# A change to a kernel

A Trainium2 kernel in raw Bass for eight cores. Each change is traced through the code before it is run; then its result is given, and at the end why.

## The inputs

From the reference program:

~~~python
kernel_name = 'mk_seq_postln_d1_jaxref_1024_578cf6'
def setup_inputs(seed: int = 0):
    np.random.seed(seed)
    _w = jnp.asarray
    def _L0_attn_setup():
        import jax, jax.numpy as jnp
        import numpy as np
        import math
        BATCH, L, D_IN, N_STATE, D_OUT = (16, 2048, 1024, 1024, 1024)
        INIT_SCALE = 0.5
        CLAMP = 1000000.0
        LN_EPS = 1e-05
        key = jax.random.key(seed)
        ku, ka, kb, kc = jax.random.split(key, 4)
        u = jax.random.normal(ku, (BATCH, L, D_IN), dtype=jnp.float32)
        A_diag = jax.random.normal(ka, (N_STATE,), dtype=jnp.float32) * 0.1
        Bmat = jax.random.normal(kb, (N_STATE, D_IN), dtype=jnp.float32) * (INIT_SCALE / math.sqrt(D_IN))
        Cmat = jax.random.normal(kc, (D_OUT, N_STATE), dtype=jnp.float32) * (INIT_SCALE / math.sqrt(D_IN))
        Dmat = jnp.zeros((D_OUT, D_IN), dtype=jnp.float32)
        h0 = jnp.zeros((N_STATE,), dtype=jnp.float32)
        ln_gamma = jnp.ones((D_OUT,), dtype=jnp.float32)
        ln_beta = jnp.zeros((D_OUT,), dtype=jnp.float32)
        return {'u': u, 'A_diag': A_diag, 'Bmat': Bmat, 'Cmat': Cmat, 'Dmat': Dmat, 'h0': h0, 'ln_gamma': ln_gamma, 'ln_beta': ln_beta}
    _L0_attn_in = _L0_attn_setup()
    def _L0_ffn_setup():
        import jax, jax.numpy as jnp
        import numpy as np
        B, T, H = (2, 2048, 1024)
        I = 4096
        HEADS = 4
        RET = 128
        NUM_EXPERTS = 4096
        NUM_KEYS = 64
        K = 8
        key = jax.random.key(seed)
        ks = jax.random.split(key, 7)
        return {'hidden_states': jax.random.normal(ks[0], (B, T, H), jnp.float32), 'W_up': jax.random.normal(ks[1], (I, H), jnp.float32) * 0.02, 'W_down': jax.random.normal(ks[2], (H, I), jnp.float32) * 0.02, 'W_q': jax.random.normal(ks[3], (HEADS * RET, H), jnp.float32) * 0.02, 'keys': jax.random.normal(ks[4], (HEADS, NUM_KEYS, 2, RET // 2), jnp.float32) * 0.02, 'down_embed': jax.random.normal(ks[5], (NUM_EXPERTS, H), jnp.float32) * 0.02, 'up_embed': jax.random.normal(ks[6], (NUM_EXPERTS, H), jnp.float32) * 0.02}
    _L0_ffn_in = _L0_ffn_setup()
    _d = {
        "L0_attn_u": _L0_attn_in["u"],
        "L0_attn_A_diag": _L0_attn_in["A_diag"],
        "L0_attn_Bmat": _L0_attn_in["Bmat"],
        "L0_attn_Cmat": _L0_attn_in["Cmat"],
        "L0_attn_Dmat": _L0_attn_in["Dmat"],
        "L0_attn_h0": _L0_attn_in["h0"],
        "L0_attn_ln_gamma": _L0_attn_in["ln_gamma"],
        "L0_attn_ln_beta": _L0_attn_in["ln_beta"],
        "L0_ffn_W_up": _L0_ffn_in["W_up"],
        "L0_ffn_W_down": _L0_ffn_in["W_down"],
        "L0_ffn_W_q": _L0_ffn_in["W_q"],
        "L0_ffn_keys": _L0_ffn_in["keys"],
        "L0_ffn_down_embed": _L0_ffn_in["down_embed"],
        "L0_ffn_up_embed": _L0_ffn_in["up_embed"],
    }
    _x0 = _d["L0_attn_u"]
    _d["L0_attn_u"] = jax.random.normal(jax.random.fold_in(jax.random.key(seed), 1), (4, 4096, 1024), dtype=_x0.dtype)
    del _x0
    return _d
~~~

## The kernel

This version passes the check below. Parts that the changes do not touch are left out, as marked.

~~~python
import numpy as np
from contextlib import ExitStack
import concourse.bass as bass
import concourse.mybir as mybir
from concourse.bass_utils import run_bass_kernel_spmd
F32 = mybir.dt.float32
BF16 = mybir.dt.bfloat16
U16 = mybir.dt.uint16
AF = mybir.ActivationFunctionType
ALU = mybir.AluOpType
AX = mybir.AxisListType
D = 1024
T = 2048
CH = 512
NCH = T // CH
NT = T // 128
KC = D // 128
E = 4096
HEADS = 4
NR = 4
NCY = NR * NCH
EPS = 1e-5
CLAMP = 1e6
XS = 60000.0
LN_XS = float(np.log(60000.0))
LN_TOP = float(np.log(65000.0))
def build_nc():
    nc = bass.Bass("TRN2", target_bir_lowering=False, dynamic_dma_scratch_size=16384)
    dt = lambda n, s, d_, k: nc.dram_tensor(n, s, d_, kind=k).ap()
    u_own = dt("u_own", [NCH, 128, KC * CH], F32, "ExternalInput")
    u_pre = dt("u_pre", [NCH, 128, KC * CH], F32, "ExternalInput")
    u_tok = dt("u_tok", [T, D], F32, "ExternalInput")
    selv = dt("selv", [128, 1], F32, "ExternalInput")
# ... lines 34 to 50 left out
    xy_h = dt("xy_h", [NT, 128, 1024], U16, "Internal")
    ctx = ExitStack()
    sb = lambda n, s, d_: ctx.enter_context(nc.sbuf_tensor(n, s, d_))
    sem = lambda n: ctx.enter_context(nc.semaphore(n))
    arena = sb("arena", [128, 205 * 512], BF16)
    def at(kb, cols, d_):
        size = 4 if d_ == F32 else 2
        lo = int(kb * 512)
        ap = arena[:, lo:lo + cols * size // 2]
        return ap if d_ == BF16 else ap.bitcast(d_)
    acc = [at(4 * i, D, F32) for i in range(NT)]
    wg, wu, wd, we = (at(64 + 16 * i, KC * D, BF16) for i in range(4))
    bmt_s, cmt_s, dmt_s = wu, wd, we
    wq_s = at(56, 4 * D, BF16)
    keys_s = at(52, 512, BF16)
    x1T = [at(128, 4 * D, BF16), at(154, 4 * D, BF16)]
    u_first = [at(8 * g, KC * CH, BF16) for g in range(NCH)]
    u_slot = [at(136, KC * CH, BF16), at(144, KC * CH, BF16), at(56, KC * CH, BF16)]
    uT = u_first + [u_slot[1], u_slot[0], u_slot[2], u_slot[1]]
    xs = [at(152 + 8 * i, KC * CH, BF16) for i in range(2)]
    gam, bet = at(168, D, F32), at(172, D, F32)
    utk = at(176, D, F32)
# ... lines 73 to 83 left out
    junk = at(203, D, BF16)
    xyo_x, xyo_y, xyo_t = xyo[:, 0:512], xyo[:, 512:768].bitcast(BF16), xyo[:, 768:1024]
    bn2 = [at(200 + i / 16, 12, F32) for i in range(2)]
    xy = [at(136 + 2 * i, 1024, U16) for i in range(3)]
    gbuf = [at(142 + 2 * i, 1024, BF16) for i in range(6)]
    mw = [at(162 + 8 * i, 4096, BF16) for i in range(2)]
    hs = at(178, KC * CH, BF16)
    stok = [at(203 - 2 * i, 1024, BF16) for i in range(2)]
    sT = [at(186 + 2 * i, 1024, BF16) for i in range(6)]
    junk2 = at(198, 1024, BF16)
    a_fm = sb("a_fm", [128, KC], F32)
    h0_fm = sb("h0_fm", [128, KC], F32)
    h02_fm = sb("h02_fm", [128, KC], F32)
    spa = sb("spa", [128, KC], F32)
    selv_sb = sb("selv_sb", [128, 1], F32)
    id_b = sb("id_b", [128, 128], BF16)
    mhalf = sb("mhalf", [128, 1], F32)
    init2 = sb("init2", [128, KC], F32)
    st = [sb("st%d" % i, [128, 16], F32) for i in range(2)]
    st2 = [sb("st2%d" % i, [128, 16], F32) for i in range(4)]
    ps = [ctx.enter_context(nc.psum_tensor("ps%d" % i, [128, 512], F32)) for i in range(7)]
    ptr = ctx.enter_context(nc.psum_tensor("ptr", [128, 1024], BF16))
    pre_bank = [ps[0], ps[1], ps[2], ps[3]]
    s_vec, s_gb, s_id, s_wq, s_keys = sem("s_vec"), sem("s_gb"), sem("s_id"), sem("s_wq"), sem("s_keys")
    s_bmt = [sem("s_bmt%d" % i) for i in range(4)]
    s_cmt, s_dmt = sem("s_cmt"), sem("s_dmt")
    s_uT = [sem("s_uT%d" % g) for g in range(2 * NCH)]
    s_utk, s_softplus = sem("s_utk"), sem("s_softplus")
    s_bu, s_scan, s_init2 = sem("s_bu"), sem("s_scan"), sem("s_init2")
    s_fold, s_wk = sem("s_fold"), sem("s_wk")
    s_y, s_gelu, s_sq, s_ln, s_x1b, s_x1 = (sem("s_y"), sem("s_gelu"), sem("s_sq"), sem("s_ln"),
                                            sem("s_x1b"), sem("s_x1"))
    s_tr, s_trev, s_sims, s_c1, s_ex, s_x2, s_c2 = (sem("s_tr"), sem("s_trev"), sem("s_sims"), sem("s_c1"),
                                                    sem("s_ex"), sem("s_x2"), sem("s_c2"))
    s_x1st = [sem("s_x1st0"), sem("s_x1st1")]
    s_xyst = sem("s_xyst")
    s_wg = [sem("s_wg0"), sem("s_wg1")]
    s_wu = [sem("s_wu0"), sem("s_wu1")]
    s_wd = [sem("s_wd0"), sem("s_wd1")]
    s_we = [sem("s_we0"), sem("s_we1")]
    s_x1T = [sem("s_x1T0"), sem("s_x1T1")]
    s_xy = [sem("s_xy%d" % i) for i in range(3)]
    s_g, s_gev, s_up, s_h, s_outp, s_acc = (sem("s_g"), sem("s_gev"), sem("s_up"), sem("s_h"),
                                            sem("s_outp"), sem("s_acc"))
    s_mask, s_arg, s_silu, s_pair, s_stok, s_str, s_sT = (sem("s_mask"), sem("s_arg"), sem("s_silu"), sem("s_pair"),
                                                          sem("s_stok"), sem("s_str"), sem("s_sT"))
    s_ln2, s_fin, s_out = sem("s_ln2"), sem("s_fin"), sem("s_out")
    s_mhalf, s_first, s_second, s_ls, s_root2, s_ls2, s_small2 = (
        sem("s_mhalf"), sem("s_first"), sem("s_second"), sem("s_ls"), sem("s_root2"), sem("s_ls2"), sem("s_small2"))
    half = lambda w, h: w[:, h * KC * 512:(h + 1) * KC * 512]
    blk = lambda g, n: g * KC + n + 1
    def next_blocks(i):
        return (2 * (i % 4), 2 * (i % 4) + 1) if i // 4 + 1 < NCH else ()
    y_bank = lambda i, h: ps[2 + (2 * i + h) % 3]
    sim_bank = lambda i: ps[{NT - 2: 4, NT - 1: 5}.get(i, 5 + i % 2)]
    def out_order(n):
        if n in (3, 7, 11):
            return [(t, h) for h in range(2) for t in range(4)]
        return [(t, h) for t in range(4) for h in range(2)]
    def out_after(q):
        n = q // 4
        return n * 8 + max(k for k, (t, h) in enumerate(out_order(n)) if t == q % 4) + 1
    block_ = nc.Block()
    block = block_.__enter__()
    def sync_all(sp):
        for dst, src in ((a_fm[:], afmv), (h0_fm[:], h0fm), (h02_fm[:], h0v2), (selv_sb[:], selv)):
# ... lines 150 to 153 left out
        for i in range(NT):
# ... lines 155 to 159 left out
            if i == 8:
                sp.wait_ge(s_x1st[0], 32)
                sp.wait_ge(s_x1st[1], 32)
                load_x1T(sp, 0)
            if i >= 5:
                store_xy(sp, i - 5)
            if i == 14:
                sp.wait_ge(s_y, 8)
                load_xy(sp, 0)
                load_xy(sp, 1)
                load_xy(sp, 2)
        sp.wait_ge(s_y, NT)
        load_x1T(sp, 1)
        for i in range(NT - 5, NT):
            if i >= NT - 3:
                store_x1t(sp, i)
            store_xy(sp, i)
        for n in range(NCY):
            if n + 1 < NCY:
                if n > 0:
                    sp.wait_ge(s_up, n * 8)
                    load_x1T(sp, n + 1)
            for t in range(4):
                q = 4 * n + t + 3
                if q < 4 * NCY:
                    sp.wait_ge(s_arg, q - 2)
                    load_xy(sp, q)
    def store_x1t(sp, i):
        sp.wait_ge(s_trev, i + 1)
        sp.dma_start(x1t_h[i], stage[i % 2]).then_inc(s_x1st[i % 2], 16)
    def store_xy(sp, i):
        sp.wait_ge(s_c2, 3 * (i + 1))
        sp.wait_ge(s_x2, i + 1)
        sp.dma_start(xy_h[i], xyo).then_inc(s_xyst, 16)
    def load_x1T(sp, n):
        c = n % NCH
        sp.dma_start(x1T[n % 2].rearrange("p (t c) -> p t c", t=4),
                     x1t_h[4 * c:4 * c + 4].rearrange("t p c -> p t c")).then_inc(s_x1T[n % 2], 16)
    def load_xy(sp, q):
        if q < NT:
            sp.wait_ge(s_xyst, 16 * (q + 1))
        sp.dma_start(xy[q % 3], xy_h[(q // 4 % NCH) * 4 + q % 4]).then_inc(s_xy[q % 3], 16)
    def load_uT(g, i):
        u = u_pre if i < NCH else u_own
        g.dma_start(uT[i], u[i % NCH]).then_inc(s_uT[i], 16)
    def load_bmt(g, j):
        g.dma_start(bmt_s[:, j * KC * 256:(j + 1) * KC * 256], bmt[j]).then_inc(s_bmt[j], 16)
    def load_half(g, dst, src, r, h, sems):
        g.dma_start(half(dst, h), src[2 * r + h]).then_inc(sems[h], 16)
    def pool_all(g):
        load_bmt(g, 0)
# ... lines 211 to 219 left out
        load_uT(g, NCH + 1)
        g.dma_start(id_b[:], identm).then_inc(s_id, 16)
        for h in range(2):
            load_half(g, wg, det, 0, h, s_wg)
# ... lines 224 to 226 left out
        for i in range(NT):
# ... lines 228 to 233 left out
            if i == 12:
                g.wait_ge(s_bu, blk(7, KC - 1))
                for h in range(2):
                    load_half(g, wu, wupt, 0, h, s_wu)
            if i + 1 < NT:
                pool_first(g, i + 1)
# ... lines 240 to 244 left out
        for r in range(1, NR):
# ... lines 246 to 250 left out
            for h in range(2):
                load_half(g, wu, wupt, r, h, s_wu)
            for h in range(2):
                g.wait_ge(s_outp, (n - 1) * 8 + 4 * (h + 1))
                load_half(g, wd, wdnt, r, h, s_wd)
                load_half(g, we, uem, r, h, s_we)
        for i in range(NT):
            if i < 12:
                pool_small2(g, i)
            else:
                s = st2[i % 4]
                g.wait_ge(s_ln2, 4 * (i - 12) + 3)
# ... lines 263 to 268 left out
    def store_out(g, i):
        g.wait_ge(s_fin, i + 1)
        g.dma_start(out_h[i * 128:(i + 1) * 128, :], acc[i]).then_inc(s_out, 16)
    def pool_first(g, i):
        b = 4 * i
        s = st[i % 2]
        g.wait_ge(s_sq, i + 1)
        g.tensor_scalar(s[:, 3:4], s[:, 0:1], s[:, 1:2], 1.0 / D, ALU.add, ALU.mult).then_inc(s_first, 1)
        g.wait_ge(s_first, b + 1)
        g.tensor_scalar(s[:, 4:5], s[:, 3:4], s[:, 3:4], s[:, 2:3], ALU.mult, ALU.subtract).then_inc(s_first, 1)
        g.wait_ge(s_first, b + 2)
        g.tensor_scalar(s[:, 4:5], s[:, 4:5], -1.0, EPS, ALU.mult, ALU.add).then_inc(s_first, 1)
        g.wait_ge(s_first, b + 3)
        g.tensor_tensor(s[:, 5:6], s[:, 4:5], mhalf[:], ALU.pow).then_inc(s_first, 1)
# ... lines 283 to 310 left out
    def pe_bu(t, g, n, bank):
        if n == 0:
            t.wait_ge(s_uT[g], 16)
        if g == 0 and n % 2 == 0:
            t.wait_ge(s_bmt[n // 2], 16)
        for kc in range(KC):
            m = t.matmul(bank[:], bmt_s[:, (n // 2) * KC * 256 + kc * 256 + (n % 2) * 128:][:, 0:128],
                         uT[g][:, kc * CH:(kc + 1) * CH], start=(kc == 0), stop=(kc == KC - 1))
        m.then_inc(s_bu, 1)
    def pe_own_bu(t, c, n):
        t.wait_ge(s_scan, blk(NCH + c, n) - 2)
        pe_bu(t, NCH + c, n, ps[n % 2])
    def pe_y_half(t, i, h):
        c = i // 4
        o = (i % 4) * 128
        bank = y_bank(i, h)
        if 2 * i + h >= 3:
            t.wait_ge(s_gelu, 2 * i + h - 2)
        if i == 0:
            t.wait_ge(s_dmt, 16)
        for kc in range(KC):
            t.matmul(bank[:], uT[NCH + c][:, kc * CH + o: kc * CH + o + 128],
                     dmt_s[:, kc * D + h * 512: kc * D + (h + 1) * 512], start=(kc == 0), stop=False)
        if i == 0:
            t.wait_ge(s_cmt, 16)
        if i % 4 == 0:
            t.wait_ge(s_scan, blk(NCH + c, KC - 1))
        for n in range(KC):
            m = t.matmul(bank[:], xs[c % 2][:, n * CH + o: n * CH + o + 128],
                         cmt_s[:, n * D + h * 512: n * D + (h + 1) * 512], start=False, stop=(n == KC - 1))
        if h == 1:
            m.then_inc(s_y, 1)
    def pe_fold(t):
        t.wait_ge(s_wq, 16)
        t.wait_ge(s_keys, 16)
        for kc in range(KC):
            bank = ps[6] if kc % 2 == 0 else ps[5]
            if kc >= 2:
                t.wait_ge(s_wk, kc - 1)
            for jb in range(8):
                m = t.matmul(bank[:, jb * 64:(jb + 1) * 64],
                             wq_s[:, (jb // 2) * D + kc * 128:(jb // 2) * D + (kc + 1) * 128],
                             keys_s[:, jb * 64:(jb + 1) * 64], start=True, stop=True)
            m.then_inc(s_fold, 1)
    def pe_tr(t, i):
        t.wait_ge(s_x1b, i + 1)
        if i == 0:
            t.wait_ge(s_id, 16)
        else:
            t.wait_ge(s_trev, i)
        for k in range(KC):
            m = t.transpose(ptr[:, k * 128:(k + 1) * 128], x1b[i % 2][:, k * 128:(k + 1) * 128], id_b[:])
        m.then_inc(s_tr, 1)
    def pe_sims(t, i):
        t.wait_ge(s_trev, i + 1)
        if i == 0:
            t.wait_ge(s_wk, KC)
        elif i == NT - 2:
            t.wait_ge(s_gelu, 2 * NT)
        elif i == NT - 1:
            t.wait_ge(s_c1, 6 * (NT - 3))
        elif i >= 2:
            t.wait_ge(s_c1, 6 * (i - 1))
        for kc in range(KC):
            m = t.matmul(sim_bank(i)[:], stage[i % 2][:, kc * 128:(kc + 1) * 128], wk[:, kc * 512:(kc + 1) * 512],
                         start=(kc == 0), stop=(kc == KC - 1))
        m.then_inc(s_sims, 1)
    def pe_g(t, n, tt):
        q = 4 * n + tt
        if tt == 0:
            t.wait_ge(s_x1T[n % 2], 16 * (n // 2 + 1))
        for h in range(2):
            if q == 0:
                t.wait_ge(s_scan, blk(7, KC - 1))
            else:
                t.wait_ge(s_gev, 2 * q + h - 1)
            if tt == 0 and n % NCH == 0:
                t.wait_ge(s_wg[h], 16 * (n // NCH + 1))
            for kc in range(KC):
                m = t.matmul(ps[h][:], x1T[n % 2][:, tt * D + kc * 128: tt * D + (kc + 1) * 128],
                             half(wg, h)[:, kc * 512:(kc + 1) * 512], start=(kc == 0), stop=(kc == KC - 1))
            m.then_inc(s_g, 1)
    def pe_up(t, n, i):
        if n % NCH == 0 and i % 4 == 0:
            t.wait_ge(s_wu[i // 4], 16 * (n // NCH + 1))
        if n > 0 or i >= 2:
            t.wait_ge(s_h, n * 8 + i - 1)
        else:
            t.wait_ge(s_gelu, 2 * (NT - 1) + i + 1)
        rhs = x1T[n % 2].rearrange("p (t k c) -> p k t c", t=4, k=KC)
        for kc in range(KC):
            m = t.matmul(ps[2 + i % 2][:], half(wu, i // 4)[:, kc * 512 + (i % 4) * 128: kc * 512 + (i % 4 + 1) * 128], rhs[:, kc],
                         start=(kc == 0), stop=(kc == KC - 1))
        m.then_inc(s_up, 1)
    def pe_out(t, n, k):
        tt, h = out_order(n)[k]
        idx = n * 8 + k
        bank = ps[4 + idx % 3]
        if k == 0:
            t.wait_ge(s_h, (n + 1) * 8)
        if n % NCH == 0:
            t.wait_ge(s_wd[h], 16 * (n // NCH + 1))
            t.wait_ge(s_we[h], 16 * (n // NCH + 1))
        if idx == 0:
            t.wait_ge(s_gelu, 2 * NT)
            t.wait_ge(s_c1, 6 * NT)
        elif idx >= 3:
            t.wait_ge(s_acc, idx - 2)
        for ic in range(KC):
            t.matmul(bank[:], hs[:, ic * CH + tt * 128: ic * CH + (tt + 1) * 128],
                     half(wd, h)[:, ic * 512:(ic + 1) * 512], start=(ic == 0), stop=False)
        t.wait_ge(s_sT, 4 * n + tt + 1)
        for ec in range(KC):
            m = t.matmul(bank[:], sT[(4 * n + tt) % 6][:, ec * 128:(ec + 1) * 128],
                         half(we, h)[:, ec * 512:(ec + 1) * 512], start=False, stop=(ec == KC - 1))
        m.then_inc(s_outp, 1)
    def pe_str(t, q):
        t.wait_ge(s_stok, q + 1)
        if q == 0:
            t.wait_ge(s_trev, NT)
        else:
            t.wait_ge(s_sT, q)
        for ec in range(KC):
            m = t.transpose(ptr[:, ec * 128:(ec + 1) * 128], stok[q % 2][:, ec * 128:(ec + 1) * 128], id_b[:])
        m.then_inc(s_str, 1)
    def tensor_all(t):
        for g in range(NCH):
            for n in range(KC):
                k = g * KC + n
                if k >= 4:
                    t.wait_ge(s_scan, k - 3)
                pe_bu(t, g, n, pre_bank[n % 4])
        for n in range(KC):
            if n == 0:
                t.wait_ge(s_scan, blk(NCH - 1, KC - 1))
            pe_own_bu(t, 0, n)
        for i in range(NT):
            blocks = next_blocks(i)
            pe_y_half(t, i, 0)
            if blocks:
                pe_own_bu(t, i // 4 + 1, blocks[0])
            pe_y_half(t, i, 1)
            if blocks:
                pe_own_bu(t, i // 4 + 1, blocks[1])
            if i == 0:
                pe_fold(t)
            if i >= 2:
                pe_tr(t, i - 2)
            if i >= 3:
                pe_sims(t, i - 3)
        pe_g(t, 0, 0)
        pe_tr(t, NT - 2)
        pe_sims(t, NT - 3)
        pe_g(t, 0, 1)
        pe_sims(t, NT - 2)
        pe_g(t, 0, 2)
        pe_g(t, 0, 3)
        pe_up(t, 0, 0)
        pe_tr(t, NT - 1)
        pe_up(t, 0, 1)
        pe_sims(t, NT - 1)
        pe_up(t, 0, 2)
        for i in range(3, 8):
            pe_up(t, 0, i)
        pe_g(t, 1, 0)
        pe_g(t, 1, 1)
        pe_str(t, 0)
        pe_out(t, 0, 0)
        pe_out(t, 0, 1)
        pe_g(t, 1, 2)
        pe_str(t, 1)
        pe_out(t, 0, 2)
        pe_out(t, 0, 3)
        pe_g(t, 1, 3)
        pe_str(t, 2)
        pe_out(t, 0, 4)
        pe_out(t, 0, 5)
        pe_str(t, 3)
        pe_out(t, 0, 6)
        pe_out(t, 0, 7)
        for i in range(8):
            pe_up(t, 1, i)
            if i == 5:
                pe_str(t, 4)
        pe_g(t, 2, 0)
        pe_str(t, 5)
        for tt in range(1, 4):
            pe_g(t, 2, tt)
        for k in range(8):
            pe_out(t, 1, k)
            if k == 1:
                pe_str(t, 6)
            if k == 4:
                pe_str(t, 7)
        pe_ups(t, 2)
        for n in range(3, NCY):
            pe_g(t, n, 0)
            pe_g(t, n, 1)
            pe_str(t, 4 * n - 2)
            pe_g(t, n, 2)
            pe_g(t, n, 3)
            for k in range(8):
                pe_out(t, n - 1, k)
                if k == 1:
                    pe_str(t, 4 * n - 1)
            pe_ups(t, n)
        pe_str(t, 4 * NCY - 2)
        for k in range(8):
            pe_out(t, NCY - 1, k)
            if k == 3:
                pe_str(t, 4 * NCY - 1)
    def pe_ups(t, n):
        for i in range(8):
            pe_up(t, n, i)
            if i == 1:
                pe_str(t, 4 * n)
            if i == 5:
                pe_str(t, 4 * n + 1)
    def act_gelu(sc, i):
        for h in range(2):
            if h == 0:
                sc.wait_ge(s_y, i + 1)
            sc.activation(acc[i][:, h * 512:(h + 1) * 512], y_bank(i, h)[:], AF.Gelu,
                          accum_out=st[i % 2][:, h:h + 1]).then_inc(s_gelu, 1)
        sc.wait_ge(s_gelu, 2 * i + 2)
        if i >= 2:
            sc.wait_ge(s_ls, 2 * (i - 1))
        sc.activation(junk, acc[i], AF.Square, scale=1.0 / 32.0,
                      accum_out=st[i % 2][:, 2:3]).then_inc(s_sq, 1)
    def act_norm(sc, i):
        sc.wait_ge(s_second, 5 * (i + 1))
        if i >= 2:
            sc.wait_ge(s_tr, i - 1)
        sc.activation(x1b[i % 2], acc[i], AF.Identity, bias=st[i % 2][:, 7:8], scale=st[i % 2][:, 6:7]).then_inc(s_x1b, 1)
        sc.activation(acc[i], acc[i], AF.Identity, bias=st[i % 2][:, 7:8], scale=st[i % 2][:, 6:7]).then_inc(s_x1, 1)
    def act_stat(sc, i):
        sc.wait_ge(s_ln, 4 * (i + 1))
        sc.wait_ge(s_sq, min(i + 2, NT))
        sc.activation(junk, acc[i], AF.Identity, accum_out=st[i % 2][:, 10:11]).then_inc(s_ls, 1)
        sc.wait_ge(s_ls, 2 * i + 1)
        sc.activation(junk, acc[i], AF.Square, scale=1.0 / 32.0, accum_out=st[i % 2][:, 11:12]).then_inc(s_ls, 1)
    def act_trev(sc, i):
        sc.wait_ge(s_tr, i + 1)
        if i >= 2:
            sc.wait_ge(s_x1st[i % 2], 16 * (i // 2))
            sc.wait_ge(s_sims, i - 1)
        sc.activation(stage[i % 2], ptr[:], AF.Copy).then_inc(s_trev, 1)
    def act_exp(sc, i):
        sc.wait_ge(s_c1, 6 * (i + 1))
        sc.activation(ex, ex, AF.Exp).then_inc(s_ex, 1)
        sc.wait_ge(s_ex, i + 1)
        if i > 0:
            sc.wait_ge(s_xyst, 16 * i)
        src = ex[:, 0:256].rearrange("p (h i) -> p i h", h=HEADS)
        sc.activation(xyo_x.rearrange("p (i h b) -> p i h b", h=HEADS, b=2),
                      src[:, :, :, None].to_broadcast([128, 64, HEADS, 2]), AF.Copy, scale=XS).then_inc(s_x2, 1)
    def act_gev(sc, n, tt):
        q = 4 * n + tt
        if q >= 6:
            sc.wait_ge(s_arg, q - 5)
        for h in range(2):
            sc.wait_ge(s_g, 2 * q + h + 1)
            sc.activation(gbuf[q % 6][:, h * 512:(h + 1) * 512], ps[h][:], AF.Copy).then_inc(s_gev, 1)
    def act_silu(sc, q):
        sc.wait_ge(s_arg, q + 1)
        sc.activation(mw[q % 2], mw[q % 2], AF.Silu, scale=1.0 / XS).then_inc(s_silu, 1)
    def act_h(sc, n, i):
        sc.wait_ge(s_up, n * 8 + i + 1)
        sc.activation(hs[:, i * CH:(i + 1) * CH], ps[2 + i % 2][:], AF.Silu).then_inc(s_h, 1)
    def act_sT(sc, q):
        sc.wait_ge(s_str, q + 1)
        if q >= 6:
            sc.wait_ge(s_outp, out_after(q - 6))
        elif q == 0:
            sc.wait_ge(s_x1st[0], 16 * 8)
            sc.wait_ge(s_x1st[1], 16 * 8)
        sc.activation(sT[q % 6], ptr[:], AF.Copy).then_inc(s_sT, 1)
    def act_stat2(sc, n, tt):
        i = 4 * (n % NCH) + tt
        s = st2[tt]
        sc.wait_ge(s_acc, n * 8 + 2 * tt + 2)
        if i > 0:
            sc.wait_ge(s_ls2, 2 * i)
        sc.activation(junk2, acc[i], AF.Identity, accum_out=s[:, 10:11]).then_inc(s_ls2, 1)
        sc.wait_ge(s_ls2, 2 * i + 1)
        sc.activation(junk2, acc[i], AF.Square, scale=1.0 / 32.0, accum_out=s[:, 11:12]).then_inc(s_ls2, 1)
    def act_fin(sc, i):
        s = st2[i % 4]
        if i < 12:
            sc.wait_ge(s_small2, 5 * (i + 1))
        else:
            sc.wait_ge(s_ln2, 4 * (i - 12 + 1))
        sc.activation(acc[i], acc[i], AF.Identity, bias=s[:, 7:8], scale=s[:, 6:7]).then_inc(s_fin, 1)
    def scalar_all(sc):
        sc.wait_ge(s_vec, 64)
        sc.activation(spa[:], a_fm[:], AF.Exp).then_inc(s_softplus, 1)
        sc.wait_ge(s_softplus, 2)
        sc.activation(spa[:], spa[:], AF.Ln).then_inc(s_softplus, 1)
        for i in range(NT):
            act_gelu(sc, i)
            if i == 0:
                for kc in range(KC):
                    sc.wait_ge(s_fold, kc + 1)
                    sc.activation(wk[:, kc * 512:(kc + 1) * 512], (ps[6] if kc % 2 == 0 else ps[5])[:],
                                  AF.Copy).then_inc(s_wk, 1)
            if i >= 1:
                act_stat(sc, i - 1)
# ... lines 618 to 625 left out
        act_trev(sc, NT - 2)
        act_gev(sc, 0, 1)
        act_exp(sc, NT - 4)
        act_norm(sc, NT - 1)
        act_gev(sc, 0, 2)
        act_exp(sc, NT - 3)
        act_gev(sc, 0, 3)
        act_trev(sc, NT - 1)
        sc.wait_ge(s_sims, NT)
        act_h(sc, 0, 0)
        act_h(sc, 0, 1)
        act_exp(sc, NT - 2)
        for i in range(2, 6):
            act_h(sc, 0, i)
        act_exp(sc, NT - 1)
        act_h(sc, 0, 6)
        act_h(sc, 0, 7)
        act_gev(sc, 1, 0)
        act_gev(sc, 1, 1)
        act_silu(sc, 0)
        act_sT(sc, 0)
        act_silu(sc, 1)
        act_gev(sc, 1, 2)
        act_sT(sc, 1)
        act_silu(sc, 2)
        act_gev(sc, 1, 3)
        act_sT(sc, 2)
        act_silu(sc, 3)
        act_sT(sc, 3)
        act_silu(sc, 4)
        for i in range(8):
            act_h(sc, 1, i)
            if i == 5:
                act_sT(sc, 4)
        act_silu(sc, 5)
        act_gev(sc, 2, 0)
        act_sT(sc, 5)
        act_gev(sc, 2, 1)
        act_gev(sc, 2, 2)
        act_silu(sc, 6)
        act_gev(sc, 2, 3)
        act_sT(sc, 6)
        act_silu(sc, 7)
        act_sT(sc, 7)
        act_silu(sc, 8)
        for i in range(8):
            act_h(sc, 2, i)
            if i == 1:
                act_sT(sc, 8)
            if i == 2:
                act_silu(sc, 9)
            if i == 5:
                act_sT(sc, 9)
        for n in range(3, NCY):
            act_cycle(sc, n)
        act_sT(sc, 4 * NCY - 2)
        act_fin(sc, NT - 6)
        act_sT(sc, 4 * NCY - 1)
        act_fin(sc, NT - 5)
        for tt in range(4):
            act_fin(sc, NT - 4 + tt)
    def act_cycle(sc, n):
        q = 4 * n
        done = 4 * ((n - 1) % NCH)
        last = n - 1 >= (NR - 1) * NCH
        act_gev(sc, n, 0)
        if n == 3:
            act_silu(sc, q - 2)
        act_gev(sc, n, 1)
        act_sT(sc, q - 2)
        act_gev(sc, n, 2)
        act_gev(sc, n, 3)
        if n == 3:
            act_silu(sc, q - 1)
        act_silu(sc, q)
        if last and done > 0:
            act_fin(sc, done - 2)
        act_sT(sc, q - 1)
        if last:
            act_stat2(sc, n - 1, 0)
        act_silu(sc, q + 1)
        if last and done > 0:
            act_fin(sc, done - 1)
        if last:
            act_stat2(sc, n - 1, 1)
            act_stat2(sc, n - 1, 2)
        if n > 3:
            act_silu(sc, q + 2)
        if last:
            act_fin(sc, done)
            act_stat2(sc, n - 1, 3)
        for i in range(8):
            act_h(sc, n, i)
            if i == 1:
                act_sT(sc, q)
            if i == 3 and n == 3:
                act_silu(sc, q + 2)
            if i == 5:
                act_sT(sc, q + 1)
                if last:
                    act_fin(sc, done + 1)
                if n > 3:
                    act_silu(sc, q + 3)
        if n == 3:
            act_silu(sc, q + 3)
    def dve_scan(v, g, n, bank):
        v.wait_ge(s_bu, blk(g, n))
        if g == 0:
            initial = h0_fm[:, n:n + 1]
        elif g == NCH:
            initial = init2[:, n:n + 1]
        else:
            initial = xs[(g - 1) % 2][:, (n + 1) * CH - 1:(n + 1) * CH]
            v.wait_ge(s_scan, blk(g - 1, n))
        v.tensor_tensor_scan(xs[g % 2][:, n * CH:(n + 1) * CH], a_fm[:, n:n + 1].to_broadcast([128, CH]), bank[:],
                             initial, ALU.mult, ALU.add).then_inc(s_scan, 1)
    def dve_own_scan(v, c, n):
        if n == 0 and c >= 2:
            v.wait_ge(s_y, 4 * (c - 1))
        dve_scan(v, NCH + c, n, ps[n % 2])
    def dve_norm(v, i):
        b = 4 * i
# ... lines 748 to 760 left out
    def dve_c1(v, i):
# ... lines 762 to 767 left out
        r8v = r8.rearrange("p (h a) -> p h a", h=HEADS)
        v.wait_ge(s_sims, i + 1)
        for jb in range(8):
            m = v.max(out=mx8[:, jb * 8:(jb + 1) * 8], in_=psim[:, jb * 64:(jb + 1) * 64])
# ... lines 772 to 808 left out
    def dve_select(v, n, tt):
        q = 4 * n + tt
        i0 = (n // NCH) * 16
        v.wait_ge(s_xy[q % 3], 16 * (q // 3 + 1))
        x2 = xy[q % 3][:, i0 * 8:(i0 + 16) * 8].rearrange("p (i h b) -> p i h b", h=HEADS, b=2)
        th = xy[q % 3][:, 768:1024].rearrange("p (h a b) -> p h a b", h=HEADS, b=2)
        m5 = mw[q % 2].rearrange("p (i h a b) -> p i h a b", h=HEADS, a=32, b=2)
        for h in range(HEADS):
            m = v.tensor_tensor(m5[:, :, h], x2[:, :, h][:, :, None, :].to_broadcast([128, 16, 32, 2]),
                                th[:, h][:, None].to_broadcast([128, 16, 32, 2]), ALU.is_ge)
        m.then_inc(s_mask, 1)
    def dve_first(v, n, tt):
        q = 4 * n + tt
        i0 = (n // NCH) * 16
        x2 = xy[q % 3][:, i0 * 8:(i0 + 16) * 8].rearrange("p (k b) -> p k b", b=2)
        m4 = mw[q % 2].rearrange("p (k a b) -> p k a b", a=32, b=2)
        v.wait_ge(s_mask, 3 * q + 1)
        v.tensor_tensor(m4, m4, x2[:, :, None, :].to_broadcast([128, 64, 32, 2]), ALU.mult).then_inc(s_mask, 1)
    def dve_second(v, n, tt):
        q = 4 * n + tt
        y = xy[q % 3][:, 512:768].bitcast(BF16)
        m3 = mw[q % 2].rearrange("p (i k) -> p i k", k=256)
        v.wait_ge(s_mask, 3 * q + 2)
        v.tensor_tensor(m3, m3, y[:, None, :].to_broadcast([128, 16, 256]), ALU.mult).then_inc(s_mask, 1)
    def dve_arg(v, n, tt):
        q = 4 * n + tt
        g3 = gbuf[q % 6].rearrange("p (i j) -> p i j", j=64)
        m4 = mw[q % 2].rearrange("p (i h j) -> p i h j", h=HEADS, j=64)
        v.wait_ge(s_gev, 2 * q + 2)
        v.wait_ge(s_mask, 3 * q + 3)
        v.tensor_tensor(m4, m4, g3[:, :, None, :].to_broadcast([128, 16, HEADS, 64]), ALU.mult).then_inc(s_arg, 1)
    def dve_sum(v, q):
        m3 = mw[q % 2].rearrange("p (i k) -> p i k", k=256)
        v.wait_ge(s_silu, q + 1)
        v.tensor_tensor(m3[:, :, 0:128], m3[:, :, 0:128], m3[:, :, 128:256], ALU.add).then_inc(s_pair, 1)
        if q >= 2:
            v.wait_ge(s_str, q - 1)
        elif q == 1:
            v.wait_ge(s_xyst, 16 * NT)
        else:
            v.wait_ge(s_ls, 2 * NT)
        v.wait_ge(s_pair, q + 1)
        v.tensor_tensor(stok[q % 2].rearrange("p (i j) -> p i j", j=64), m3[:, :, 0:64], m3[:, :, 64:128],
                        ALU.add).then_inc(s_stok, 1)
    def dve_acc(v, n, k):
        tt, h = out_order(n)[k]
        idx = n * 8 + k
        a = acc[4 * (n % NCH) + tt][:, h * 512:(h + 1) * 512]
        v.wait_ge(s_outp, idx + 1)
        if n < NCH:
            v.wait_ge(s_x1, NT)
        else:
            v.wait_ge(s_acc, (n - NCH + 1) * 8)
        v.tensor_tensor(a, a, ps[4 + idx % 3][:], ALU.add).then_inc(s_acc, 1)
        if n == NCY - 1 and h == 1:
            dve_stats2(v, n, tt)
    def dve_stats2(v, n, tt):
# ... lines 866 to 878 left out
    def vector_all(v):
# ... lines 880 to 887 left out
        v.wait_ge(s_scan, blk(NCH - 1, KC - 1))
        last = xs[(NCH - 1) % 2].rearrange("p (n c) -> p n c", n=KC)[:, :, CH - 1]
        v.scalar_tensor_tensor(init2[:], last, selv_sb[:, 0:1], h02_fm[:], ALU.mult, ALU.add).then_inc(s_init2, 1)
        v.wait_ge(s_init2, 1)
# ... lines 892 to 919 left out
        dve_gates(v, 2, 3, None, ())
        for n in range(3, NCY):
            first = 0 if n == 3 else 1
            for tt in range(4):
                k = 4 * (tt - first)
                dve_gates(v, n, tt, n - 1, range(k, k + 4) if 0 <= k < 8 else ())
        dve_sum(v, 4 * NCY - 1)
        for k in range(8):
            dve_acc(v, NCY - 1, k)
    def dve_gates(v, n, tt, n_out, ks):
        q = 4 * n + tt
# ... lines 931 to 941 left out
        if ks:
            dve_acc(v, n_out, ks[0] if late else ks[2])
        dve_arg(v, n, tt)
        if ks:
            dve_acc(v, n_out, ks[1] if late else ks[3])
    block.sync(sync_all)
    block.gpsimd(pool_all)
# ... lines 949 to 951 left out
    block_.__exit__(None, None, None)
    return nc, ctx
def shard_inputs(inputs):
    f32 = lambda x: np.ascontiguousarray(np.asarray(x, dtype=np.float32))
    u = f32(inputs["L0_attn_u"])
    Bm = f32(inputs["L0_attn_Bmat"])
    Cm = f32(inputs["L0_attn_Cmat"])
    Dm = f32(inputs["L0_attn_Dmat"])
    A = f32(inputs["L0_attn_A_diag"])
# ... lines 961 to 968 left out
    ue = f32(inputs["L0_ffn_up_embed"])
    fm = lambda v: np.ascontiguousarray(v.reshape(KC, 128).T)
    kp = np.zeros((128, 512), np.float32)
    for p in range(2):
# ... lines 973 to 976 left out
    def by_parts(w, cols):
        k = w.shape[0] // 128
        return np.ascontiguousarray(w.reshape(k, 128, -1, cols).transpose(2, 1, 0, 3).reshape(-1, 128, k * cols))
    def by_ranges(w):
        return np.concatenate([by_parts(w[r * 1024:(r + 1) * 1024], 512) for r in range(NR)])
# ... lines 982 to 989 left out
    }
    zeros_u = np.zeros((NCH, 128, KC * CH), np.float32)
    zkc = np.zeros((128, KC), np.float32)
    in_maps = []
    for c in range(8):
        b, half = c // 2, c % 2
        m = dict(shared)
        m["u_tok"] = np.ascontiguousarray(u[b, half * T:(half + 1) * T])
        m["u_own"] = by_parts(m["u_tok"].T, CH)
        m["u_pre"] = by_parts(u[b, :T].T, CH) if half else zeros_u
        m["selv"] = np.full((128, 1), float(half), np.float32)
        m["h0v2"] = zkc if half else fm(h0)
        in_maps.append(m)
    return in_maps
def kernel(**inputs):
    in_maps = shard_inputs(inputs)
    nc, ctx = build_nc()
    ctx.close()
    res = run_bass_kernel_spmd(nc, in_maps, core_ids=list(range(8)))
    out = np.zeros((4, 4096, D), np.float32)
    for c in range(8):
        b, half = c // 2, c % 2
        out[b, half * T:(half + 1) * T] = np.asarray(res.results[c]["out"])
    return out
~~~

## The check

Each version is built for the chip and then run in the instruction-level simulator with its race detector on. The run must end, and the outputs must be finite and agree with the reference within bounds. A version can fail by a data race, a semaphore race, a deadlock, NaN or inf, wrong values, a read of memory that it has not written, or a refusal by the build. The simulator fills memory that was never written with NaN and refuses most reads of bytes that still belong to an earlier tile. The race detector takes semaphore waits and drains, with what follows from them, as order. Queue order serves between TensorE's matmuls and transposes, except in the row-tile case below; on another engine it does not order a compute instruction's write after an earlier compute instruction's read, whatever the distance. It also counts as data races, when nothing orders them, two engines on one PSUM bank and 32-partition quadrant, reads included; two matmuls from different row tiles of one tiling mode into one bank and quadrant; and two Pool instructions in which different Q7 cores both read or both write the same 16 partitions, the cores being counted from each operand's start partition. A wait on an engine's compute instruction covers its earlier compute instructions. Most reads of SBUF or PSUM bytes last written under another tensor's name are refused, padding included.

## Change 1, to the kernel above

~~~diff
--- before.py
+++ after.py
@@ -101,8 +101,9 @@
     init2 = sb("init2", [128, KC], F32)
     st = [sb("st%d" % i, [128, 16], F32) for i in range(2)]
     st2 = [sb("st2%d" % i, [128, 16], F32) for i in range(4)]
-    ps = [ctx.enter_context(nc.psum_tensor("ps%d" % i, [128, 512], F32)) for i in range(7)]
-    ptr = ctx.enter_context(nc.psum_tensor("ptr", [128, 1024], BF16))
+    ps = [ctx.enter_context(nc.psum_tensor("ps%d" % i, [128, 512], F32)) for i in range(8)]
+    ptr = ps[7][:].bitcast(BF16)
+    up_bank = lambda idx: ps[(2, 3, 7)[idx % 3]]
     pre_bank = [ps[0], ps[1], ps[2], ps[3]]
     s_vec, s_gb, s_id, s_wq, s_keys = sem("s_vec"), sem("s_gb"), sem("s_id"), sem("s_wq"), sem("s_keys")
     s_bmt = [sem("s_bmt%d" % i) for i in range(4)]
@@ -125,8 +126,9 @@
     s_xy = [sem("s_xy%d" % i) for i in range(3)]
     s_g, s_gev, s_up, s_h, s_outp, s_acc = (sem("s_g"), sem("s_gev"), sem("s_up"), sem("s_h"),
                                             sem("s_outp"), sem("s_acc"))
-    s_mask, s_arg, s_silu, s_pair, s_stok, s_str, s_sT = (sem("s_mask"), sem("s_arg"), sem("s_silu"), sem("s_pair"),
-                                                          sem("s_stok"), sem("s_str"), sem("s_sT"))
+    s_mask, s_arg, s_silu, s_pair, s_stok = (sem("s_mask"), sem("s_arg"), sem("s_silu"), sem("s_pair"),
+                                                  sem("s_stok"))
+    s_sT = [sem("s_sT%d" % i) for i in range(6)]
     s_ln2, s_fin, s_out = sem("s_ln2"), sem("s_fin"), sem("s_out")
     s_mhalf, s_first, s_second, s_ls, s_root2, s_ls2, s_small2 = (
         sem("s_mhalf"), sem("s_first"), sem("s_second"), sem("s_ls"), sem("s_root2"), sem("s_ls2"), sem("s_small2"))
@@ -180,13 +182,25 @@
                     sp.wait_ge(s_up, n * 8)
                     load_x1T(sp, n + 1)
             for t in range(4):
-                q = 4 * n + t + 3
-                if q < 4 * NCY:
-                    sp.wait_ge(s_arg, q - 2)
-                    load_xy(sp, q)
+                q = 4 * n + t
+                if q > 0:
+                    transpose_gates(sp, q - 1)
+                if q + 3 < 4 * NCY:
+                    sp.wait_ge(s_arg, q + 1)
+                    load_xy(sp, q + 3)
+        transpose_gates(sp, 4 * NCY - 1)
     def store_x1t(sp, i):
         sp.wait_ge(s_trev, i + 1)
         sp.dma_start(x1t_h[i], stage[i % 2]).then_inc(s_x1st[i % 2], 16)
+    def transpose_gates(sp, q):
+        sp.wait_ge(s_stok, q + 1)
+        if q >= 6:
+            sp.wait_ge(s_outp, out_after(q - 6))
+        elif q == 0:
+            sp.wait_ge(s_x1st[0], 16 * 8)
+            sp.wait_ge(s_x1st[1], 16 * 8)
+            sp.wait_ge(s_sims, NT)
+        sp.dma_start_transpose(sT[q % 6].rearrange("p (k c) -> p k c", k=KC), stok[q % 2]).then_inc(s_sT[q % 6], 16)
     def store_xy(sp, i):
         sp.wait_ge(s_c2, 3 * (i + 1))
         sp.wait_ge(s_x2, i + 1)
@@ -393,13 +407,16 @@
     def pe_up(t, n, i):
         if n % NCH == 0 and i % 4 == 0:
             t.wait_ge(s_wu[i // 4], 16 * (n // NCH + 1))
-        if n > 0 or i >= 2:
-            t.wait_ge(s_h, n * 8 + i - 1)
+        idx = n * 8 + i
+        if idx >= 3:
+            t.wait_ge(s_h, idx - 2)
+        elif idx < 2:
+            t.wait_ge(s_gelu, 2 * (NT - 1) + i + 1)
         else:
-            t.wait_ge(s_gelu, 2 * (NT - 1) + i + 1)
+            t.wait_ge(s_trev, NT)
         rhs = x1T[n % 2].rearrange("p (t k c) -> p k t c", t=4, k=KC)
         for kc in range(KC):
-            m = t.matmul(ps[2 + i % 2][:], half(wu, i // 4)[:, kc * 512 + (i % 4) * 128: kc * 512 + (i % 4 + 1) * 128], rhs[:, kc],
+            m = t.matmul(up_bank(idx)[:], half(wu, i // 4)[:, kc * 512 + (i % 4) * 128: kc * 512 + (i % 4 + 1) * 128], rhs[:, kc],
                          start=(kc == 0), stop=(kc == KC - 1))
         m.then_inc(s_up, 1)
     def pe_out(t, n, k):
@@ -419,20 +436,11 @@
         for ic in range(KC):
             t.matmul(bank[:], hs[:, ic * CH + tt * 128: ic * CH + (tt + 1) * 128],
                      half(wd, h)[:, ic * 512:(ic + 1) * 512], start=(ic == 0), stop=False)
-        t.wait_ge(s_sT, 4 * n + tt + 1)
+        t.wait_ge(s_sT[(4 * n + tt) % 6], 16 * ((4 * n + tt) // 6 + 1))
         for ec in range(KC):
             m = t.matmul(bank[:], sT[(4 * n + tt) % 6][:, ec * 128:(ec + 1) * 128],
                          half(we, h)[:, ec * 512:(ec + 1) * 512], start=False, stop=(ec == KC - 1))
         m.then_inc(s_outp, 1)
-    def pe_str(t, q):
-        t.wait_ge(s_stok, q + 1)
-        if q == 0:
-            t.wait_ge(s_trev, NT)
-        else:
-            t.wait_ge(s_sT, q)
-        for ec in range(KC):
-            m = t.transpose(ptr[:, ec * 128:(ec + 1) * 128], stok[q % 2][:, ec * 128:(ec + 1) * 128], id_b[:])
-        m.then_inc(s_str, 1)
     def tensor_all(t):
         for g in range(NCH):
             for n in range(KC):
@@ -474,58 +482,22 @@
             pe_up(t, 0, i)
         pe_g(t, 1, 0)
         pe_g(t, 1, 1)
-        pe_str(t, 0)
-        pe_out(t, 0, 0)
-        pe_out(t, 0, 1)
-        pe_g(t, 1, 2)
-        pe_str(t, 1)
-        pe_out(t, 0, 2)
-        pe_out(t, 0, 3)
-        pe_g(t, 1, 3)
-        pe_str(t, 2)
-        pe_out(t, 0, 4)
-        pe_out(t, 0, 5)
-        pe_str(t, 3)
-        pe_out(t, 0, 6)
-        pe_out(t, 0, 7)
+        for tt in range(4):
+            if tt < 2:
+                pe_g(t, 1, 2 + tt)
+            pe_out(t, 0, 2 * tt)
+            pe_out(t, 0, 2 * tt + 1)
         for i in range(8):
             pe_up(t, 1, i)
-            if i == 5:
-                pe_str(t, 4)
-        pe_g(t, 2, 0)
-        pe_str(t, 5)
-        for tt in range(1, 4):
-            pe_g(t, 2, tt)
-        for k in range(8):
-            pe_out(t, 1, k)
-            if k == 1:
-                pe_str(t, 6)
-            if k == 4:
-                pe_str(t, 7)
-        pe_ups(t, 2)
-        for n in range(3, NCY):
-            pe_g(t, n, 0)
-            pe_g(t, n, 1)
-            pe_str(t, 4 * n - 2)
-            pe_g(t, n, 2)
-            pe_g(t, n, 3)
+        for n in range(2, NCY):
+            for tt in range(4):
+                pe_g(t, n, tt)
             for k in range(8):
                 pe_out(t, n - 1, k)
-                if k == 1:
-                    pe_str(t, 4 * n - 1)
-            pe_ups(t, n)
-        pe_str(t, 4 * NCY - 2)
+            for i in range(8):
+                pe_up(t, n, i)
         for k in range(8):
             pe_out(t, NCY - 1, k)
-            if k == 3:
-                pe_str(t, 4 * NCY - 1)
-    def pe_ups(t, n):
-        for i in range(8):
-            pe_up(t, n, i)
-            if i == 1:
-                pe_str(t, 4 * n)
-            if i == 5:
-                pe_str(t, 4 * n + 1)
     def act_gelu(sc, i):
         for h in range(2):
             if h == 0:
@@ -576,15 +548,7 @@
         sc.activation(mw[q % 2], mw[q % 2], AF.Silu, scale=1.0 / XS).then_inc(s_silu, 1)
     def act_h(sc, n, i):
         sc.wait_ge(s_up, n * 8 + i + 1)
-        sc.activation(hs[:, i * CH:(i + 1) * CH], ps[2 + i % 2][:], AF.Silu).then_inc(s_h, 1)
-    def act_sT(sc, q):
-        sc.wait_ge(s_str, q + 1)
-        if q >= 6:
-            sc.wait_ge(s_outp, out_after(q - 6))
-        elif q == 0:
-            sc.wait_ge(s_x1st[0], 16 * 8)
-            sc.wait_ge(s_x1st[1], 16 * 8)
-        sc.activation(sT[q % 6], ptr[:], AF.Copy).then_inc(s_sT, 1)
+        sc.activation(hs[:, i * CH:(i + 1) * CH], up_bank(n * 8 + i)[:], AF.Silu).then_inc(s_h, 1)
     def act_stat2(sc, n, tt):
         i = 4 * (n % NCH) + tt
         s = st2[tt]
@@ -643,44 +607,29 @@
         act_gev(sc, 1, 0)
         act_gev(sc, 1, 1)
         act_silu(sc, 0)
-        act_sT(sc, 0)
         act_silu(sc, 1)
         act_gev(sc, 1, 2)
-        act_sT(sc, 1)
         act_silu(sc, 2)
         act_gev(sc, 1, 3)
-        act_sT(sc, 2)
         act_silu(sc, 3)
-        act_sT(sc, 3)
         act_silu(sc, 4)
         for i in range(8):
             act_h(sc, 1, i)
-            if i == 5:
-                act_sT(sc, 4)
         act_silu(sc, 5)
         act_gev(sc, 2, 0)
-        act_sT(sc, 5)
         act_gev(sc, 2, 1)
         act_gev(sc, 2, 2)
         act_silu(sc, 6)
         act_gev(sc, 2, 3)
-        act_sT(sc, 6)
         act_silu(sc, 7)
-        act_sT(sc, 7)
         act_silu(sc, 8)
         for i in range(8):
             act_h(sc, 2, i)
-            if i == 1:
-                act_sT(sc, 8)
             if i == 2:
                 act_silu(sc, 9)
-            if i == 5:
-                act_sT(sc, 9)
         for n in range(3, NCY):
             act_cycle(sc, n)
-        act_sT(sc, 4 * NCY - 2)
         act_fin(sc, NT - 6)
-        act_sT(sc, 4 * NCY - 1)
         act_fin(sc, NT - 5)
         for tt in range(4):
             act_fin(sc, NT - 4 + tt)
@@ -692,7 +641,6 @@
         if n == 3:
             act_silu(sc, q - 2)
         act_gev(sc, n, 1)
-        act_sT(sc, q - 2)
         act_gev(sc, n, 2)
         act_gev(sc, n, 3)
         if n == 3:
@@ -700,7 +648,6 @@
         act_silu(sc, q)
         if last and done > 0:
             act_fin(sc, done - 2)
-        act_sT(sc, q - 1)
         if last:
             act_stat2(sc, n - 1, 0)
         act_silu(sc, q + 1)
@@ -716,12 +663,9 @@
             act_stat2(sc, n - 1, 3)
         for i in range(8):
             act_h(sc, n, i)
-            if i == 1:
-                act_sT(sc, q)
             if i == 3 and n == 3:
                 act_silu(sc, q + 2)
             if i == 5:
-                act_sT(sc, q + 1)
                 if last:
                     act_fin(sc, done + 1)
                 if n > 3:
@@ -842,7 +786,7 @@
         v.wait_ge(s_silu, q + 1)
         v.tensor_tensor(m3[:, :, 0:128], m3[:, :, 0:128], m3[:, :, 128:256], ALU.add).then_inc(s_pair, 1)
         if q >= 2:
-            v.wait_ge(s_str, q - 1)
+            v.wait_ge(s_sT[(q - 2) % 6], 16 * ((q - 2) // 6 + 1))
         elif q == 1:
             v.wait_ge(s_xyst, 16 * NT)
         else:
~~~

### Trace

1. The hunks in order:
   - `ps` grows to 8 tensors, `ptr = ps[7][:].bitcast(BF16)`, and `up_bank` rotates ps2, ps3, ps7.
   - `s_str` goes; `s_sT` becomes six semaphores.
   - `sync_all` gains `transpose_gates(q-1)` ahead of `load_xy(q+3)`, and a final call for q=63.
   - `transpose_gates` is a DMA transpose from `stok[q % 2]` to `sT[q % 6]`.
   - `pe_up` gets new waits and banks, and `pe_out` waits on `s_sT[slot]`.
   - `pe_str`, `pe_ups` and `act_sT` are removed with all their calls; the PE order is rewritten as loops.
   - `act_h` reads `up_bank`.
   - `dve_sum` waits on `s_sT` of q-2 instead of `s_str`.

2. PSUM space and names. There were seven tensors of 512 fp32 (2 KiB) plus `ptr` of 1024 bf16 (2 KiB); now there are eight of 2 KiB, so still eight banks. The bitcast of a [128,512] F32 view gives [128,1024] BF16, which `pe_tr` slices and `act_trev` reads. Both uses belong to tensor ps7, so no bytes are read under another name. A transpose output keeps its input's 2-byte dtype, with even unit-step runs, which the Trainium skill's PSUM page says land properly.

3. Does ps7 collide between transposes and `pe_up`? The first `pe_up` on ps7 is idx 2, which waits `t.wait_ge(s_trev, NT)`, so act_trev(15) has read it. In PE order `pe_tr(t, NT - 1)` comes before `pe_up(t, 0, 1)`, and no later `pe_tr` exists. ACT runs `act_trev(sc, NT - 1)` before `act_h(sc, 0, 0)`, so that wait can be met. From then on only `pe_up` writes the bank.

4. Bank rotation. idx 0 uses ps2 and waits s_gelu 31; idx 1 uses ps3 and waits 32. y_bank(15,0) is ps[2+30%3]=ps2 and y_bank(15,1) is ps3, so both match. idx 3 uses ps2 and waits s_h 1, the read of idx 0. idx 65 uses ps7 (65%3=2) and waits s_h 63, which covers idx 62, also on ps7. idx 127 waits 125, covering idx 124. `act_h` uses the same `n * 8 + i`, and s_h rises in that order.

5. Does `act_h` overwrite `hs` while `pe_out(n-1)` reads it? `act_h(n,0)` waits s_up 8n+1. The PE loop puts all eight `pe_out(n-1, k)` before `pe_up(n, 0)`, for n=1 as well, so the completion covers those reads.

6. The transpose operands. `stok` is [128,1024] bf16 at 203 and 201 KiB; `sT` is at 186 to 198 KiB, viewed as [128,8,128]. Both are 32-byte aligned, the destination is SBUF, the dtype is two bytes, and 128 is a multiple of 16. SP is an HWDGE issuer, as the skill's DMA page demands. Block k must hold the transpose of columns 128k to 128k+127, which is what `pe_out` reads at `ec * 128`; the 3-D view gives that block layout, though the builder's exact shape check is not printed.

7. Do two transposing streams meet? The DMA page warns of silent corruption between streams. Every printed transpose DMA is issued by SP, so there is a single stream; Pool's printed loads are plain or casting copies. No remote writes are seen.

8. What else occupies 186 to 198 KiB before transpose 0? The layout lines are partly left out. ACT once wrote `sT`, so the waits it had passed, the PE wait among them, supplied order; the DMA has only its waits. `s_stok` 1 follows dve_sum(0), which waits s_silu 1. ACT issues silu(0) after `act_exp(NT-1)` and `act_gev(1,1)`, and the latter waits on `pe_g(1,1)`. Hence earlier ACT work and PE work through `pe_g(1,1)` are covered, along with earlier DVE work. `s_sims` 16 also names the stage and wk reads, and `pe_tr(15)` precedes them. The two `s_x1st` waits at 128 cover the stage stores. The old write required s_stok too, so unseen DVE users are ordered no worse. For slots 1 to 5, dve_sum(1) adds s_xyst 256.

9. Reuse of `sT`. Transpose 6 rewrites slot 0 after `out_after(0)`=2, both halves of token block 0. Transpose 18 waits out_after(12): n=3, order by halves, t=0 at k=0 and 4, giving 29. Transpose 63 waits out_after(57): n=14, t=1, last k=3, giving 116. In each case PE had waited for the prior transpose in that slot, so the two DMA writes are ordered as well.

10. Semaphore values. Slot q%6 gains 16 per transpose. q=0 waits 16, q=6 waits 32, q=63 waits 16*(10+1)=176 on slot 3, the 11th increment there (3, 9, ..., 63). By step 9 no two increments on one semaphore are in flight together, so partial counts cannot mix.

11. `stok` reuse: dve_sum(2) waits s_sT[0] at 16, so the DMA has read stok[0]. dve_sum(63) waits for q=61, slot 1, 176, again the 11th. q=0 and q=1 keep their waits on `s_ls` and `s_xyst`.

12. Can SP's new waits lock the machine at the start? Transpose 0 stands before load_xy(4). It needs silu(0), hence gev(1,1), hence x1T[1], loaded before the loop. arg(0) needs xy 0, preloaded. `pe_out(0,0)` waits for sT 0, after pe_g(1,2), while silu(0) needs only pe_g(1,1). Transpose 2 needs silu(2), preceded by gev(1,2), whose PE work comes before `pe_out(0,0)`. silu(3) follows gev(1,3), whose PE work needs only sT 0. All can proceed.

13. In general load_xy(q+3) now follows transpose q-1, needing dve_sum(q-1). `dve_gates` is partly left out, but mw has two slots, so sum(q-1) must precede select(q+1) for the original to hold, which is earlier than select(q+3). Middle trip n=4: transposes 15, 16, 17, 18. The top wait s_up 32 needs pe_up(3), hence pe_out(2) and sT up to 11, already issued. pe_out(3,3) needs sT 15, the first transpose of the trip. Transpose 18 waits s_outp 29, reached through pe_out(3,4), which needs acc(3,1), printed in gates(4,1), whose xy 17 is loaded already. For n=2, transpose 10 needs silu(10), after gev(3,0); x1T(3) is loaded at the top of that trip.

14. The tail: transpose 62 in trip 15 and transpose 63 after it need silu(62) and silu(63), both in act_cycle(15). `pe_out(15,6)` then gets sT 63. x1T loads still wait s_up, and every such load precedes the pe_g that needs it.

15. Waits lost with `act_sT`. Later ACT writes have their own waits: `act_gev` on s_arg, `act_h` on s_up, `act_stat2` on s_acc, `act_fin` on s_small2 or s_ln2. Nothing printed leaned on the removed s_outp wait.

16. Weighing: no fault follows from the printed lines. The riskiest access is the DMA write of `sT` over retired phase-one buffers, closed by `s_stok`, the `s_x1st` pair and `sp.wait_ge(s_sims, NT)`. Remaining doubt lies in the builder's treatment of the SBUF-to-SBUF transpose and in the unseen DVE order. The forecast is a pass.

Verdict before the run: it passes the check (chance of passing: 80 in 100).

### Result

The version passed the check. It also gave the right result on a Trainium2 chip.

## Why change 1 passed

A near version deadlocked:

~~~text
DeadlockException: Deadlock detected!
simulate(): machine quiescent with 5 timeline(s) still parked — deadlock:
  Core 0: DVE waits for ACT, ACT waits for DVE.
  Core 0: DVE is stuck at I-9774 (EventSemaphore, just before kernel.py:786): s_silu (Sem163) is 19 and must be >= 20. ACT I-7935 (Activation, kernel.py:548) would add 1, but comes 1 instruction after I-7934, where ACT is stuck; 32 more instructions would add to it.
  Core 0: ACT is stuck at I-7934 (EventSemaphore, just before kernel.py:548): s_arg (Sem162) is 20 and must be >= 21. DVE I-9783 (TensorTensor, kernel.py:782) would add 1, but comes 9 instructions after I-9774, where DVE is stuck; 43 more instructions would add to it.
[cut]
~~~

From that version to this one:

~~~diff
--- before.py
+++ after.py
@@ -666,4 +666,5 @@
             if i == 3 and n == 3:
                 act_silu(sc, q + 2)
+            if i == 5:
                 if last:
                     act_fin(sc, done + 1)
~~~

The near version broke in the deletions from ACT. In `act_cycle`, `act_sT(sc, q + 1)` stood first under `if i == 5:`, and that guard also carries `act_fin(sc, done + 1)` and `act_silu(sc, q + 3)`. This version drops only the call and keeps the guard.

The near version lacks the guard, so the lines below it fall under `if i == 3 and n == 3:`. There `n > 3` is false, and `last` is false too, since n - 1 = 2 is below 12. Neither call is ever issued. For n = 3 the final `act_silu(sc, q + 3)` still gives silu(15). For n = 4, silu(16), (17) and (18) run and (19) is missing.

The message matches: `s_silu` is 19 while DVE needs 20, which is `dve_sum` of q = 19. ACT has gone on to silu(20), which needs `s_arg` 21, but `s_arg` is 20. The add to 21 comes 9 instructions behind the stuck DVE wait. Each engine runs its stream in order, so neither moves.

The rule comes from the code and the message: every q needs one silu, issued in order. With the guard, silu(4n+3) runs at i = 5 for each n above 3.

The trace in hindsight. The forecast was right. Steps 12 to 14 decided it, by following the new SP transposes through silu, `pe_out` and the loads; steps 9 to 11 fixed the slot counts. The recount agrees: 29 and 116 for `out_after`, 176 as the 11th increment on slots 1 and 3, banks ps2, ps3, ps7 for `pe_up`. Step 14 places silu(63) in act_cycle(15), which rests on the kept `if i == 5:`; no step examined that guard for the middle trips, where the near version broke. Steps 8 and 13 lean partly on left-out lines (layout, DVE order), and step 6 on an unprinted shape check. The passing run settles those doubts in the simulator; the chip's right result agrees with the transposed layout.

To carry over. When calls are deleted from a guarded block in an unrolled engine stream, check that the guard remains for its other statements, and count one producer per index, for a middle trip too, against the consumer's semaphore target.
